# A change to a kernel

A Trainium2 kernel in raw Bass. Each change is traced through the code before it is run; then its result is given, and at the end why.

## The inputs

From the reference program:

~~~python
kernel_name = 'mk_adaln_attn_ffn_d2_seqx_r4_e9ee0b'
~~~

The reference program's inputs, by name, type and shape:

~~~text
x: float32 [32, 64, 256]
itok_B_0_7: int32 [32]
itok_B_0_2: int32 [32]
itok_B_0_8: int32 [32]
L0_cond_weight: float32 [8, 256, 256]
L0_cond_bias: float32 [8, 256]
L0_attn_wqkv: float32 [256, 3072]
L0_attn_wo: float32 [1024, 256]
L0_cond2_Wi0: float32 [5, 256, 1024]
L0_cond2_Wi1: float32 [5, 256, 1024]
L0_cond2_Wo: float32 [5, 1024, 256]
L0_cond2_sWi0: float32 [256, 1024]
L0_cond2_sWi1: float32 [256, 1024]
L0_cond2_sWo: float32 [1024, 256]
L0_cond2_g0: float32 [512, 256]
L0_cond2_g1: float32 [256, 2]
L0_ffn_router_weight: float32 [8, 256]
L0_ffn_router_bias: float32 [8]
L0_ffn_gate_up_proj: float32 [8, 1024, 256]
L0_ffn_gate_up_proj_bias: float32 [8, 1024]
L0_ffn_down_proj: float32 [8, 256, 512]
L0_ffn_down_proj_bias: float32 [8, 256]
L1_cond_wi: float32 [1024, 256]
L1_cond_wo: float32 [256, 1024]
L1_cond_common_wi_a: float32 [16, 256]
L1_cond_common_wi_b: float32 [1024, 16]
L1_cond_common_wo_a: float32 [16, 1024]
L1_cond_common_wo_b: float32 [256, 16]
L1_cond_experts_wi_a: float32 [8, 16, 256]
L1_cond_experts_wi_b: float32 [8, 1024, 16]
L1_cond_experts_wo_a: float32 [8, 16, 1024]
L1_cond_experts_wo_b: float32 [8, 256, 16]
L1_attn_W_attn: float32 [768, 256]
L1_attn_b_attn: float32 [768]
L1_attn_W_proj: float32 [256, 256]
L1_attn_b_proj: float32 [256]
L1_cond2_W1: float32 [10, 256, 64]
L1_cond2_b1: float32 [10, 64]
L1_cond2_W2: float32 [10, 64, 256]
L1_cond2_b2: float32 [10, 256]
L1_cond2_gamma: float32 [10, 256]
L1_cond2_beta: float32 [10, 256]
L1_ffn_W: float32 [256, 256]
L1_ffn_b: float32 [256]
L1_ffn_V_r: float32 [256, 32]
L1_ffn_C: float32 [256, 32]
~~~

## The kernel

This version passes the check below. Parts that the changes do not touch are left out, as marked.

~~~python
from contextlib import ExitStack
import numpy as np
import concourse.bass as bass
from concourse import mybir
F32 = mybir.dt.float32
F32R = mybir.dt.float32r
I32 = mybir.dt.int32
ALU = mybir.AluOpType
ACT = mybir.ActivationFunctionType
AX = mybir.AxisListType
P = 128
B, S, D = 32, 64, 256
N = B * S
KT = D // P
PAIRS = N // P
TB = 512
NTB = N // TB
HEADS = 16
HD0 = 64
HD1 = D // HEADS
QF = HEADS * HD0
# ... lines 22 to 25 left out
SLOTS = 4
BLOCKS = (B + E2 * (SLOTS - 1)) // SLOTS
EM, IM = 8, 512
# ... lines 29 to 35 left out
def bcast(ap, axis, n):
    ap = ap.unsqueeze(axis)
    shape = list(ap.shape)
    shape[axis] = n
    return ap.to_broadcast(shape)
def wait(eng, sem, value):
    if isinstance(value, int) and value <= 0:
        return
    eng.wait_ge(sem, value)
def live(p):
    return not isinstance(p, int) or 0 <= p < PAIRS
LEAD, TAIL = 3, 3
def pipeline(eng, step):
    for i in range(-2, LEAD):
        step(i, i % 2)
    trips = (PAIRS - 2 - LEAD) // 2
    with eng.Fori(0, trips) as t:
        for u in range(2):
            step(t * 2 + (LEAD + u), (LEAD + u) % 2)
    for i in range(LEAD + 2 * trips, PAIRS + TAIL):
        step(i, i % 2)
# ... lines 57 to 59 left out
        def sb(name, shape, dt=F32, c=ctx, side=None):
            return c.enter_context(nc.sbuf_tensor(name, shape, dt, side=side))
        def sem(name, kept=False):
            s = nc.alloc_semaphore(name=name)
            if not kept:
                used.append(s)
            return s
# ... lines 67 to 70 left out
        used = []
        banks = [ctx.enter_context(nc.psum_tensor(f"bank{k}", [P, 512], F32)) for k in range(8)]
        xT = sb("xT", [P, KT, N + SLOTS * S])
        ident = sb("ident", [P, P])
        mask = sb("mask", [P, S])
# ... lines 76 to 107 left out
            zT = sb("zT", [P, KT, N], F32, c0, "right")
# ... lines 109 to 118 left out
    for dst, name, done in zip(w, ("c2_Wi0", "c2_Wi1", "c2_Wo"), sems):
        sp.dma_start(dst[:, :, :], io[name][bass.ds(e, 1), :, :].rearrange("e (k p) n -> p (e k) n", p=P)).then_inc(done, 16)
def attention0(nc, io, banks, sb0, sem, xT, ident, mask, cols, samp, samp_i, oh_sub, oh_lora, oh_lang,
               oh_lang10, slot_sample, block_expert, b_ws, b_w):
    with ExitStack() as c:
        def sb(name, shape, dt=F32):
            return sb0(name, shape, dt, c)
# ... lines 126 to 137 left out
        rc = [sb(f"rc{k}", [P, 512]) for k in range(2)]
        rs = [sb(f"rs{k}", [P, 512]) for k in range(2)]
        qk = [sb(f"qk{k}", [P, 2 * QF]) for k in range(2)]
        v = [sb(f"v{k}", [P, QF]) for k in range(2)]
        qT = sb("qT", [P, HEADS // 2, P])
        kpad = sb("kpad", [P, HEADS // 2, 2, P])
        sc = sb("sc", [P, HEADS, S])
        ex = sb("ex", [P, HEADS, S])
        mx = sb("mx", [P, HEADS])
        sm = sb("sm", [P, HEADS])
        ri = sb("ri", [P, HEADS])
        pr = sb("pr", [P, HEADS, P])
        prT = sb("prT", [P, HEADS, P])
        ctxT = sb("ctxT", [P, QF // P, P])
# ... lines 152 to 186 left out
        with nc.Block() as block:
# ... lines 188 to 195 left out
                def step(i, par):
                    p = i + 2
                    if not live(p):
                        return
                    wait(sp, a_cond, p - 1)
                    for s in range(2):
                        e = sp.value_load(samp_i[0:1, 0, bass.ds(p * 2 + s, 1)], min_val=0, max_val=E0 - 1)
                        sp.dma_start(wsub[par][:, s, :, :], io["c0_wT"][bass.ds(e, 1), :, :].rearrange(
                            "e (k p) o -> p (e k) o", p=P)).then_inc(a_w[par], 16)
                    if isinstance(p, int) and p == 0:
                        for n in range(3):
                            sp.dma_start(w3[n], io["a0_wqkv"][:, n * QF:(n + 1) * QF].rearrange(
                                "(k p) n -> p k n", p=P)).then_inc(a_w3[n], 16)
                        sp.dma_start(wo[:, :, :], io["a0_wo"].rearrange("(k p) n -> p k n", p=P)).then_inc(a_wo, 16)
                        for n in rt:
                            sp.dma_start(rt[n][:], io["rt_" + n]).then_inc(a_route, 16)
# ... lines 212 to 223 left out
                def step(i, par):
                    if isinstance(i, int) and i == 0:
                        pool.wait_ge(a_whi, 3)
                        pool.tensor_tensor(w3_2[2][1][:, :, :], w3[2], w3_2[2][0][:, :, :].bitcast(F32),
                                           ALU.subtract).then_inc(a_wvlo, 1)
                    p = i + 2
                    if live(p):
                        wait(pool, a_cond, p - 1)
                        pool.tensor_copy(xs[par][:, :, :], xT[:, :, bass.ds(p * P, P)]).then_inc(a_xs, 1)
                    for half in range(2):
                        if live(i):
                            if half == 0:
                                wait(pool, a_tq_ready, 4 * (i - 2) + 4)
                            for c2 in range(2):
                                n = 4 * i + 2 * half + c2
                                wait(pool, a_rope, n + 1)
                                ch = 2 * half + c2
                                pool.tensor_tensor(qk[par][:, ch * 512:(ch + 1) * 512], rc[c2][:, :],
                                                   rs[c2][:, :], ALU.add).then_inc(a_add, 1)
                        if half == 0 and live(i - 2):
                            wait(pool, a_rec, i - 1)
                            if isinstance(i, int) and i == 2:
                                pool.wait_ge(a_zero, 3)
                            wait(pool, a_tp_ready, 4 * (i - 3) + 4)
                            if live(i):
                                pool.wait_ge(a_add, 4 * i + 2)
                            if live(i + 2):
                                pool.wait_ge(a_xs, i + 3)
                            pool.tensor_tensor(pr[0:S, :, 0:S], ex[0:S, :, :], bcast(ri[0:S, :], 2, S), ALU.mult).then_inc(a_p0, 1)
                            pool.wait_ge(a_p0, i - 1)
                            pool.tensor_tensor(pr[S:P, :, S:P], ex[S:P, :, :], bcast(ri[S:P, :], 2, S), ALU.mult).then_inc(a_p, 1)
                            pool.wait_ge(a_p, i - 1)
# ... lines 256 to 420 left out
            def _(dve):
# ... lines 422 to 456 left out
                    then(dve.tensor_tensor(hit[:, :, :], hit[:, :, :], rt["sm"][:, :, :], ALU.mult))
# ... lines 458 to 476 left out
                def step(i, par):
# ... lines 478 to 512 left out
                    if live(i - 1):
                        p = i - 1
                        wait(dve, a_exp, p)
                        for f in range(4):
                            dve.wait_ge(a_s_ready, 4 * p + f + 1)
                            for s in range(2):
                                rows = slice(S * s, S * s + S)
                                last = dve.tensor_tensor(
# ... lines 521 to 532 left out
    return t if isinstance(t, bass.AP) else t[tuple(slice(None) for _ in t.shape)]
# ... lines 534 to 537 left out
def gated_ffn(nc, io, banks, sb0, sem, xT, eo, sT, slot_sample, block_expert, ws, b_w, g_w, g_in):
    with ExitStack() as c:
        def sb(name, shape, dt=F32):
            return sb0(name, shape, dt, c)
        SW = SLOTS * S
# ... lines 543 to 558 left out
        def piece(t, q):
            w = t[q // 2]
            half = w.shape[1] // 2
            return w[:, (q % 2) * half:(q % 2 + 1) * half, :]
        with nc.Block() as block:
# ... lines 564 to 580 left out
            def _(pool):
                def gather(v):
                    for j in range(SLOTS):
                        s = pool.value_load(slot_sample[0:1, bass.ds(v * SLOTS + j, 1)], min_val=0, max_val=B + SLOTS - 1)
                        last = pool.tensor_copy(xg[:, :, j * S:(j + 1) * S], xT[:, :, bass.ds(s * S, S)])
# ... lines 586 to 698 left out
            def _(dve):
# ... lines 700 to 703 left out
                def scatter(u, par, j):
# ... lines 705 to 708 left out
                    for o in range(KT):
                        last = dve.tensor_copy(eo[:, o, bass.ds(s * S, S)], banks[4 + 2 * par + o][:, j * S:(j + 1) * S])
                    if j == SLOTS - 1:
                        last.then_inc(b_o, 1)
                def store(u, par, j):
# ... lines 714 to 716 left out
                    for o in range(KT):
                        last = dve.tensor_copy(sT[:, o, bass.ds((u - BLOCKS) * SW, SW)], banks[4 + 2 * par + o][:, 0:SW])
# ... lines 719 to 769 left out
def mix(nc, io, banks, sb0, sem, eo, sT, hh, hl, lgT, weights, g_w, g_in):
    ws, wh, wl, m_w, m_whi, m_wlo = weights
    with ExitStack() as c:
        def sb(name, shape, dt=F32):
            return sb0(name, shape, dt, c)
# ... lines 775 to 779 left out
        zs = sb("zs", [P, B])
# ... lines 781 to 794 left out
        with nc.Block() as block:
# ... lines 796 to 832 left out
            def _(act):
# ... lines 834 to 840 left out
                for t in range(NTB):
                    act.wait_ge(g_l, t + 1)
                    last = act.activation(lgT[:, t * TB:(t + 1) * TB], banks[2 + t][0:EM, :], ACT.Copy)
# ... lines 844 to 874 left out
def mixture(nc, io, banks, sb0, sem, hh, hl, lgT, ident, weights, acc):
    ws, wh, wl, m_w, m_whi, m_wlo = weights
    with ExitStack() as c:
        def sb(name, shape, dt=F32):
            return sb0(name, shape, dt, c)
# ... lines 880 to 900 left out
        def steps(two_experts, eng, peel=0):
            two_experts(0)
            with eng.Fori(1, EM // 2 - peel) as t:
                two_experts(t)
            for t in range(EM // 2 - peel, EM // 2):
                two_experts(t)
        def last(t, par):
            return isinstance(t, int) and t * 2 + par == EM - 1
        with nc.Block() as block:
# ... lines 910 to 917 left out
            def _(pe):
# ... lines 919 to 927 left out
                def bias(tb):
                    pe.wait_ge(m_ct, 2 if tb == 0 else PAIRS // 4)
                    wait(pe, m_b, 2 * (tb - 1))
                    for b in range(2):
                        for tt in range(2):
                            at = (4 * tb + 2 * b + tt) * P
# ... lines 934 to 945 left out
                def down(n, par, wpar, b):
                    pe.wait_ge(m_al, n * JT + JT)
                    wait(pe, m_d, 2 * (n - 2) + b + 1)
                    for tt in range(2):
                        at = (2 * b + tt) * P
# ... lines 951 to 988 left out
            def _(act):
# ... lines 990 to 994 left out
                def two_experts(t):
                    for par in range(2):
                        for tb in range(NTB):
                            n = (t * 2 + par) * NTB + tb
                            for j in range(JT):
# ... lines 1000 to 1008 left out
                                if isinstance(m, int) and 3 <= m < 3 + NTB:
                                    act.wait_ge(m_b_ready, m - 2)
                                    for b in range(2):
                                        at = 4 * (m - 3) + 2 * b
# ... lines 1013 to 1026 left out
            def _(dve):
# ... lines 1028 to 1070 left out
                def add_down(e, n, tb, b):
# ... lines 1072 to 1075 left out
                    for tt in range(2):
                        t = 4 * tb + 2 * b + tt
                        last = dve.scalar_tensor_tensor(
# ... lines 1079 to 1109 left out
def attention1_tensors(sb, sem, c):
    w = {n: sb("n_" + n, s, F32, c) for n, s in dict(
        wat=[P, KT, 3 * D], bv=[P, D], wp=[P, KT, D], bp=[P, KT],
        bat=[P, 4],
        fac=[P, 2, S],
        hm=[P, P // HD1]).items()}
# ... lines 1116 to 1123 left out
def lora_ffn(nc, io, banks, sb0, sem, xT, zT, acc, ident, oh_lora, n_w, n_in):
    with ExitStack() as c:
        def sb(name, shape, dt=F32):
            return sb0(name, shape, dt, c)
# ... lines 1128 to 1153 left out
        FW, FO = KT * 2, FT // 2
# ... lines 1155 to 1168 left out
        def steps(two, eng):
            two(0)
            with eng.Fori(1, NTB // 2) as t:
                two(t)
        def first(u):
            return isinstance(u, int) and u == 0
        with nc.Block() as block:
            @block.sync
            def _(sp):
                sp.dma_start(eia[:, :, :], io["l_eiaT"].rearrange("(k p) n -> p k n", p=P)).then_inc(l_e[0], 16)
                sp.dma_start(eib[:, :], io["l_eibT"]).then_inc(l_e[1], 16)
                for dst, name in ((cia, "l_cia"), (cib, "l_cibT"), (coa, "l_coa"), (cob, "l_cobT")):
                    sp.dma_start(dst[:, :], io[name]).then_inc(l_small, 16)
# ... lines 1182 to 1187 left out
            def _(pe):
# ... lines 1189 to 1197 left out
                for n in range(FW + FO):
# ... lines 1199 to 1204 left out
                    else:
                        for g in range(2):
                            at = (2 * (n - FW) + g) * P
                            mm = pe.matmul(banks[4 + n % 4][:, g * D:(g + 1) * D], coa[:, at:at + P], cob[:, :],
# ... lines 1209 to 1219 left out
                def up(u, f):
                    m = FT * u + f
                    if isinstance(m, int) and m < 2:
                        pe.wait_ge(l_lowl, m + 1)
                    wait(pe, l_hl, m - 1)
                    at = bass.ds(u * TB, TB)
                    for k in range(KT):
                        mm3(pe, banks[f % 2][:, :], [w[:, k, f * P:(f + 1) * P] for w in wi2],
                            [x[:, k, at] for x in x2], k == 0, False)
                    if f == 0 and isinstance(u, int):
                        pe.wait_ge(l_lowl, u + 1)
                    mm3(pe, banks[f % 2][:, :], [w[:, f * P:(f + 1) * P] for w in eib2], [x[:, at] for x in low2],
                        False, True).then_inc(l_h_ready, 1)
                def second(u, par, f):
                    pe.wait_ge(l_hl, FT * u + (f + 1))
                    if f == 0:
                        if isinstance(u, int) and u < 2:
# ... lines 1237 to 1265 left out
                steps(two, pe)
# ... lines 1267 to 1269 left out
            def _(pool):
                for n, (src, (hi, lo), _) in enumerate(pieces):
                    pool.wait_ge(l_wh, n + 1)
                    pool.tensor_tensor(whole(lo), src, whole(hi).bitcast(F32), ALU.subtract).then_inc(l_wl, 1)
            @block.scalar
            def _(act):
                def split(n):
# ... lines 1277 to 1281 left out
                    act.activation(whole(hi), src, ACT.Copy).then_inc(l_wh, 1)
                for n in range(XN):
# ... lines 1284 to 1286 left out
                    act.activation(x_piece(x2[0], n), x_piece(xT, n), ACT.Copy).then_inc(l_xh, 1)
                for n in range(2, 2 + FW + FO):
                    split(n)
                for t in range(NTB):
                    act.wait_ge(l_low, t + 1)
                    act.activation(low2[0][:, t * TB:(t + 1) * TB], low[t % 2][:, :], ACT.Copy).then_inc(l_lowh, 1)
                split(2 + FW + FO)
                split(3 + FW + FO)
                def lowo_hi(u):
                    act.wait_ge(l_lo, u + 1)
                    wait(act, l_o_ready, u)
                    act.activation(lowo2[0][:, :], low[0][:, :], ACT.Copy).then_inc(l_loh, 1)
# ... lines 1299 to 1306 left out
                steps(two, act)
                lowo_hi(NTB - 1)
            @block.vector
            def _(dve):
                def x_lo(n):
                    dve.wait_ge(l_xh, n + 1)
                    dve.tensor_tensor(x_piece(x2[1], n), x_piece(xT, n), x_piece(x2[0], n).bitcast(F32),
                                      ALU.subtract).then_inc(l_xl, 1)
                for n in range(XN):
                    dve.wait_ge(l_s_ready, n + 1)
                    at = x_piece(xT, n)
                    dve.tensor_tensor(at, banks[n % 4][:, :], at, ALU.add).then_inc(l_x, 1)
# ... lines 1319 to 1321 left out
                for n in range(FW + FO):
# ... lines 1323 to 1327 left out
                    at = fold((wi, wo), n)
# ... lines 1329 to 1331 left out
                    dve.scalar_tensor_tensor(at, bank, 2.0, at, ALU.mult, ALU.add).then_inc(l_f, 1)
                for t in range(NTB):
# ... lines 1334 to 1336 left out
                    dve.tensor_tensor(by(low[t % 2][:, :]), by(banks[t][:, :]),
                                      bcast(oh_lora[:, t * (TB // S):(t + 1) * (TB // S)], 2, S), ALU.mult).then_inc(l_low, 1)
                    dve.wait_ge(l_lowh, t + 1)
                    at = slice(t * TB, (t + 1) * TB)
                    dve.tensor_tensor(low2[1][:, at], low[t % 2][:, :], low2[0][:, at].bitcast(F32),
                                      ALU.subtract).then_inc(l_lowl, 1)
                def mask(u, par):
# ... lines 1344 to 1347 left out
                    dve.tensor_tensor(by(low[0][:, :]), by(banks[2 + par][:, :]),
                                      bcast(oh_lora[:, bass.ds(u * (TB // S), TB // S)], 2, S), ALU.mult).then_inc(l_lo, 1)
                def lowo_lo(u):
                    dve.wait_ge(l_loh, u + 1)
                    dve.tensor_tensor(lowo2[1][:, :], low[0][:, :], lowo2[0][:, :].bitcast(F32),
                                      ALU.subtract).then_inc(l_lol, 1)
                def store(u, par):
                    dve.wait_ge(l_o_ready, u + 1)
                    for o in range(KT):
                        last = dve.tensor_copy(zT[:, o, bass.ds(u * TB, TB)], banks[4 + 2 * par + o][:, :])
                    last.then_inc(l_o, 1)
                def two(t):
                    for par in range(2):
                        u = t * 2 + par
                        for f in range(FT):
                            if f == 1 and not first(u):
                                lowo_lo(u - 1)
                            dve.wait_ge(l_hh, FT * u + (f + 1))
                            dve.scalar_tensor_tensor(hid2[f % 2][1][:, :], banks[f % 2][:, :], 0.0,
                                                     hid2[f % 2][0][:, :].bitcast(F32), ALU.max, ALU.subtract).then_inc(l_hl, 1)
                            if f == 0 and not first(u):
                                mask(u - 1, 1 - par)
                            if f == 2 and not first(u):
                                store(u - 1, 1 - par)
                steps(two, dve)
                mask(NTB - 1, 1)
                lowo_lo(NTB - 1)
                store(NTB - 1, 1)
def attention1(nc, io, banks, sb0, sem, xT, zT, ident, mask, n_w, n_in, f_w, f_in):
# ... lines 1377 to 1563 stand in the diff
        wt=[P, KT, D], vr=[32, D], ct=[32, D], fb=[P, KT], ones=[P, P]).items()}
    return w, sem("f_in")
def load_adapter(sp, io, w, f_in):
    for n, name in (("b1", "f_b1"), ("vr", "f_vrT"), ("ct", "f_cT"), ("fb", "f_b"), ("ones", "f_ones")):
        sp.dma_start(w[n][:, :], io[name]).then_inc(f_in, 16)
    sp.dma_start(w["tab"][:, :, :], io["f_tab"]).then_inc(f_in, 16)
    for n, name in (("w1", "f_w1"), ("w2", "f_w2"), ("wt", "f_wT")):
        sp.dma_start(w[n][:, :, :], io[name].rearrange("(k p) n -> p k n", p=P)).then_inc(f_in, 16)
def adapter_ffn(nc, io, banks, sb0, sem, xT, oh_lang, oh_lang10, out, w, f_in):
    with ExitStack() as c:
        def sb(name, shape, dt=F32):
            return sb0(name, shape, dt, c)
        def halves(name, shape):
            return [sb(f"f_{name}_{part}", shape, F32R) for part in ("hi", "lo")]
        FB = 256
        NB = N // FB
        BS = FB // S
        b1, w2, tab, wt, vr, ct, fb, ones = (w[n] for n in ("b1", "w2", "tab", "wt", "vr", "ct", "fb", "ones"))
        ones_r = sb("f_ones_r", [P, P], F32R)
        w1_2, w2_2, wt_2 = (halves(n, list(w[n].shape)) for n in ("w1", "w2", "wt"))
        ps = sb("f_ps", [P, 3, KT, B])
        x2 = [halves(f"x{k}", [P, KT, FB]) for k in range(2)]
        h = [sb(f"f_h{k}", [P, FB]) for k in range(LT)]
# ... lines 1587 to 1603 left out
        def steps(eng, step):
            for i in range(4):
                step(i, i % 2)
            with eng.Fori(2, NB // 2) as t:
                for par in range(2):
                    step(t * 2 + par, par)
            for i in range(NB, NB + 3):
                step(i, i % 2)
        def on(i):
            return not isinstance(i, int) or 0 <= i < NB
        def tokens(i):
            return bass.ds(i * FB, FB)
        def by(ap):
            return ap.rearrange("p k (b n) -> p k b n", n=S)
        def of(what, i):
            return bcast(ps[:, what, :, bass.ds(i * BS, BS)], 3, S)
        def both(bank):
            return bank[:, :].rearrange("p (k n) -> p k n", k=KT)
        with nc.Block() as block:
            @block.sync
            def _(sp):
                def step(i, par):
                    if on(i - 3):
                        sp.wait_ge(f_o, i - 2)
                        sp.dma_start(out[:, tokens(i - 3)].rearrange("(k p) n -> p k n", p=P),
                                     xT[:, :, tokens(i - 3)]).then_inc(f_st, 16)
                steps(sp, step)
                sp.wait_ge(f_st, 16 * NB)
            @block.tensor
            def _(pe):
                pe.wait_ge(f_in, 144)
                for k in range(KT):
                    mm = pe.matmul(banks[7][:, k * D:(k + 1) * D], vr[:, k * P:(k + 1) * P], ct[:, :], start=True, stop=True)
                mm.then_inc(f_w_ready, 1)
                for what in range(3):
                    for k in range(KT):
                        at = (what * KT + k) * B
                        mm = pe.matmul(banks[6][:, at:at + B], tab[:, what, k * P:(k + 1) * P], oh_lang10[:, :],
# ... lines 1642 to 1657 left out
                def step(i, par):
                    if on(i):
                        if isinstance(i, int) and i == 0:
# ... lines 1661 to 1664 left out
                    if on(i - 1):
# ... lines 1666 to 1671 left out
                    if on(i - 3):
                        pe.wait_ge(f_nl, i - 2)
                        if isinstance(i, int) and i < 5:
# ... lines 1675 to 1682 left out
                    if on(i):
                        if isinstance(i, int) and i == 0:
# ... lines 1685 to 1687 left out
                    if on(i - 1):
# ... lines 1689 to 1692 left out
                    if on(i):
                        adapter(i, par, 1)
                steps(pe, step)
            @block.scalar
            def _(act):
                act.wait_ge(f_in, 144)
                def x_hi(i, par):
                    wait(act, f_a_ready, i - 1)
                    act.activation(x2[par][0][:, :, :], xT[:, :, tokens(i)], ACT.Copy).then_inc(f_xh, 1)
                x_hi(0, 0)
                act.activation(w1_2[0][:, :, :], w["w1"][:, :, :], ACT.Copy).then_inc(f_whi, 1)
                act.activation(w2_2[0][:, :, :], w2[:, :, :], ACT.Copy).then_inc(f_whi, 1)
                act.activation(ones_r[:, :], ones[:, :], ACT.Copy)
                act.wait_ge(f_w, 1)
                act.activation(wt_2[0][:, :, :], wt[:, :, :], ACT.Copy).then_inc(f_whi, 1)
# ... lines 1708 to 1711 left out
                def h_hi(i, j):
                    act.wait_ge(f_hm, LT * i + (j + 1))
                    act.activation(h2[j][0][:, :], h[j][:, :], ACT.Copy).then_inc(f_hh, 1)
                def step(i, par):
                    if on(i):
                        relu(i, 0, par)
                        relu(i, 1, par)
                        h_hi(i, 0)
                    if on(i - 1):
                        act.wait_ge(f_r, i)
                        wait(act, f_m_ready, i - 1)
                        act.activation(r2[0][:, :, :], r[1 - par][:, :, :], ACT.Copy).then_inc(f_rh, 1)
                    if on(i):
                        for j in range(2, LT):
                            relu(i, j, par)
                            h_hi(i, j - 1)
                    if on(i - 1):
                        act.wait_ge(f_c, i)
                        wait(act, f_v_ready, i - 1)
                        act.activation(sq[:, :, :], r[1 - par][:, :, :], ACT.Square).then_inc(f_sq, 1)
                    if on(i):
                        h_hi(i, LT - 1)
                        if on(i + 1):
                            x_hi(i + 1, 1 - par)
                    if on(i - 1):
                        act.wait_ge(f_var, i)
                        act.activation(sd[:, :], sd[:, :], ACT.Sqrt).then_inc(f_sd, 1)
                    if on(i - 2):
                        act.wait_ge(f_be, i - 1)
                        wait(act, f_o_ready, i - 2)
                        act.activation(n2[0][:, :, :], nm[par][:, :, :], ACT.Copy).then_inc(f_nh, 1)
                steps(act, step)
            @block.gpsimd
            def _(pool):
                def x_lo(i, par):
                    pool.wait_ge(f_xh, i + 1)
                    pool.tensor_tensor(x2[par][1][:, :, :], xT[:, :, tokens(i)], x2[par][0][:, :, :].bitcast(F32),
                                       ALU.subtract).then_inc(f_xl, 1)
                def mask(i, j):
                    pool.wait_ge(f_h, LT * i + (j + 1))
                    hj = h[j][:, :].rearrange("p (b n) -> p b n", n=S)
                    pool.tensor_tensor(hj, hj, bcast(oh_lang[:, j, bass.ds(i * BS, BS)], 2, S), ALU.mult).then_inc(f_hm, 1)
                def step(i, par):
                    if on(i):
                        for j in range(LT):
                            mask(i, j)
                    if on(i - 2):
                        at = by(nm[par][:, :, :])
                        pool.wait_ge(f_n, i - 1)
                        pool.tensor_tensor(at, at, of(1, i - 2), ALU.mult).then_inc(f_g, 1)
                        pool.wait_ge(f_g, i - 1)
                        pool.tensor_tensor(at, at, of(2, i - 2), ALU.add).then_inc(f_be, 1)
                    if on(i):
                        wait(pool, f_r, i)
                        if isinstance(i, int) and i == 0:
                            pool.wait_ge(f_t, 1)
                        pool.tensor_tensor(by(xb[:, :, :]), by(xT[:, :, tokens(i)]), of(0, i), ALU.add).then_inc(f_xb, 1)
                        if on(i + 1):
                            x_lo(i + 1, 1 - par)
# ... lines 1771 to 1773 left out
            def _(dve):
# ... lines 1775 to 1792 left out
                def step(i, par):
# ... lines 1794 to 1813 left out
                    if on(i - 1):
                        at = r[1 - par][:, :, :]
# ... lines 1816 to 1821 left out
                    if on(i - 3):
                        dve.wait_ge(f_o_ready, i - 2)
                        for k in range(KT):
                            at = xT[:, k, tokens(i - 3)]
                            last = dve.scalar_tensor_tensor(at, banks[7 - par][:, k * FB:(k + 1) * FB], fb[:, k:k + 1], at,
# ... lines 1827 to 1835 left out
def constants():
    f = np.float32
    pos = np.arange(S, dtype=f)
    half = HD0 // 2
# ... lines 1840 to 1915 left out
~~~

## The check

Each version is built for the chip and then run in the instruction-level simulator with its race detector on. The run must end, and the outputs must be finite and agree with the reference within bounds. A version can fail by a data race, a semaphore race, a deadlock, NaN or inf, wrong values, a read of memory that it has not written, or a refusal by the build. The simulator fills memory that was never written with NaN and refuses most reads of bytes that still belong to an earlier tile.

## Change 1, to the kernel above

~~~diff
--- before.py
+++ after.py
@@ -1377,187 +1377,225 @@
     with ExitStack() as c:
         def sb(name, shape, dt=F32):
             return sb0(name, shape, dt, c)
-        HT = P // HD1
+        HG = 4
+        VW = HD1 + 1
         wat, bat, bv, fac, hm, wp, bp = (n_w[n] for n in ("wat", "bat", "bv", "fac", "hm", "wp", "bp"))
-        zs = [sb(f"zs{k}", [P, KT, P]) for k in range(2)]
+        ident_r = sb("n_ident_r", [P, P], F32R)
+        mask_r = sb("n_mask_r", [P, 2 * HG, S], F32R)
+        hm4 = sb("n_hm4", [P, HG])
         qT = [sb(f"qT{k}", [P, 2, P]) for k in range(2)]
         kT = [sb(f"kT{k}", [P, 2, P]) for k in range(2)]
-        kpad = [sb(f"k1pad{k}", [P, 2, HT, P]) for k in range(2)]
-        v = [sb(f"vp{k}", [P, HEADS, 32]) for k in range(2)]
-        sc = sb("sc1", [P, HEADS, S])
-        ex = [sb(f"ex1_{k}", [P, HEADS, S]) for k in range(2)]
-        mx = sb("mx1", [P, HEADS])
-        sm = sb("sm1", [P, HEADS])
-        ri = sb("ri1", [P, HEADS])
-        pr = [sb(f"pr1_{k}", [P, HEADS, P]) for k in range(2)]
-        prT = sb("prT1", [P, HEADS, P])
-        ctxT = sb("ctxT1", [P, 2, P])
-        n_zero, n_zs, n_qk_ready, n_qk, n_kp, n_v_ready, n_v = (sem(n) for n in (
-            "n_zeroed", "n_z_staged", "n_qk_ready", "n_qk_scaled", "n_k_spread", "n_v_ready", "n_v_copied"))
-        n_s_ready, n_s, n_mx, n_sub, n_exp, n_sum, n_rec, n_p0, n_p, n_tp_ready, n_tp, n_c_ready, n_c, n_o_ready, n_o = (
-            sem(n) for n in ("n_s_ready", "n_s_masked", "n_max", "n_subtracted", "n_exp", "n_sum", "n_recip", "n_probs_half", "n_probs",
-                             "n_trp_ready", "n_trp_copied", "n_ctx_ready", "n_ctx_copied", "n_out_ready", "n_out_added"))
+        kpad = [sb(f"k1pad{k}", [P, 2, HG, P]) for k in range(2)]
+        vb = [sb(f"vb{k}", [P, 2, HEADS // 2, 2, VW]) for k in range(2)]
+        sc = sb("sc1", [P, 2, 512])
+        ex = sb("ex1", [P, 2, 512])
+        mx = sb("mx1", [P, 2, HEADS // 2])
+        rc = sb("rc1", [P, HEADS])
+        prT = sb("prT1", [P, 2, 4, P])
+        cx = sb("cx1", [P, HEADS, HD1])
+        ctxT = sb("ctxT1", [P, KT, P])
+        n_zero, n_const, n_hm, n_qk_ready, n_qk, n_kp, n_v_ready, n_v = (sem(n) for n in (
+            "n_zeroed", "n_mask_rounded", "n_head_mask", "n_qk_ready", "n_qk_scaled", "n_k_spread", "n_v_ready", "n_v_copied"))
+        n_s_ready, n_mx, n_s, n_exp, n_tp_ready, n_tp, n_c_ready, n_rec, n_c, n_ct_ready, n_ct, n_o_ready, n_o = (
+            sem(n) for n in ("n_s_ready", "n_max", "n_subtracted", "n_exp", "n_trp_ready", "n_trp_copied", "n_ctx_ready",
+                             "n_recip", "n_ctx_normed", "n_trc_ready", "n_trc_copied", "n_out_ready", "n_out_added"))
+        def on(p):
+            return 0 <= p < PAIRS
+        def steps(step):
+            for i in range(-2, PAIRS + 1):
+                step(i)
+        def half(s):
+            return slice(S * s, S * s + S)
         with nc.Block() as block:
             @block.sync
             def _(sp):
                 load_adapter(sp, io, f_w, f_in)
             @block.gpsimd
             def _(pool):
-                for t in v + pr:
-                    pool.memset(t[:, :, :], 0.0).then_inc(n_zero, 1)
+                for t in vb:
+                    pool.memset(t[:, :, :, :, :], 0.0).then_inc(n_zero, 1)
+                pool.wait_ge(n_zero, 2)
+                for t in vb:
+                    for k in range(2):
+                        pool.memset(t[half(k), :, :, k, HD1:VW], 1.0).then_inc(n_zero, 1)
                 pool.wait_ge(n_in, 112)
-                def step(i, par):
-                    if live(i - 2):
-                        if isinstance(i, int) and i == 2:
-                            pool.wait_ge(n_zero, 4)
-                        wait(pool, n_tp_ready, 4 * (i - 3) + 4)
-                        if live(i - 1):
-                            pool.wait_ge(n_kp, i)
-                        pool.wait_ge(n_rec, i - 1)
-                        pool.tensor_tensor(pr[par][0:S, :, 0:S], ex[par][0:S, :, :], bcast(ri[0:S, :], 2, S),
-                                           ALU.mult).then_inc(n_p0, 1)
-                        pool.wait_ge(n_p0, i - 1)
-                        pool.tensor_tensor(pr[par][S:P, :, S:P], ex[par][S:P, :, :], bcast(ri[S:P, :], 2, S),
-                                           ALU.mult).then_inc(n_p, 1)
-                        pool.wait_ge(n_p, i - 1)
-                    if live(i):
-                        wait(pool, n_s_ready, 4 * (i - 1))
-                        pool.wait_ge(n_qk, i + 1)
+                pool.tensor_tensor(hm4[:, :], hm[:, 0:HG], hm[:, HG:2 * HG], ALU.add).then_inc(n_hm, 1)
+                pool.wait_ge(n_hm, 1)
+                def step(i):
+                    p = i + 2
+                    if on(p):
+                        pool.wait_ge(n_qk, p + 1)
+                        wait(pool, n_s_ready, 2 * (p - 1))
                         for t in range(2):
-                            last = pool.tensor_tensor(kpad[par][:, t, :, :], bcast(kT[par][:, t, :], 1, HT),
-                                                      bcast(hm[:, :], 2, P), ALU.mult)
+                            last = pool.tensor_tensor(kpad[p % 2][:, t, :, :], bcast(kT[p % 2][:, t, :], 1, HG),
+                                                      bcast(hm4[:, :], 2, P), ALU.mult)
                         last.then_inc(n_kp, 1)
-                pipeline(pool, step)
+                steps(step)
             @block.tensor
             def _(pe):
                 pe.wait_ge(n_in, 112)
-                def step(i, par):
-                    if live(i - 1):
-                        p = i - 1
-                        pe.wait_ge(n_kp, p + 1)
-                        for f in range(4):
-                            if f == 2:
-                                wait(pe, n_v, i - 1)
-                                for k in range(KT):
-                                    mm = pe.matmul(banks[2][:, 0:D], zs[1 - par][:, k, :], wat[:, k, 2 * D:3 * D], start=k == 0,
-                                                   stop=k == KT - 1)
-                                mm.then_inc(n_v_ready, 1)
-                            wait(pe, n_s, 4 * p + f - 1)
-                            pe.matmul(banks[4 + f % 2][:, :], qT[1 - par][:, f // 2, :],
-                                      kpad[1 - par][:, f // 2, 4 * (f % 2):4 * (f % 2) + 4, :], start=True, stop=True).then_inc(n_s_ready, 1)
-                    if live(i - 3):
-                        p = i - 3
-                        pe.wait_ge(n_c, p + 1)
-                        wait(pe, n_o, p)
-                        for o in range(KT):
-                            for k in range(KT):
-                                mm = pe.matmul(banks[0][:, o * P:(o + 1) * P], wp[:, k, o * P:(o + 1) * P], ctxT[:, k, :],
-                                               start=k == 0, stop=k == KT - 1)
-                        mm.then_inc(n_o_ready, 1)
-                    if live(i + 1):
-                        pe.wait_ge(n_zs, i + 2)
-                        wait(pe, n_qk, i + 1)
-                        for t in range(4):
-                            for k in range(KT):
-                                mm = pe.matmul(banks[1][:, t * P:(t + 1) * P], wat[:, k, t * P:(t + 1) * P], zs[1 - par][:, k, :],
-                                               start=k == 0, stop=k == KT - 1)
+                def scores(p):
+                    pe.wait_ge(n_kp, p + 1)
+                    if p == 0:
+                        pe.wait_ge(n_const, 2)
+                    for j in range(2):
+                        wait(pe, n_s, 2 * (p - 1) + j + 1)
+                        pe.matmul(banks[2 + j][:, :], ident_r[:, :], mask_r[:, :, :], start=True, stop=False)
+                    for t in range(2):
+                        for s in range(2):
+                            for j in range(2):
+                                mm = pe.matmul(banks[2 + j][half(s), t * 256:(t + 1) * 256], qT[p % 2][half(j), t, half(s)],
+                                               kpad[p % 2][half(j), t, :, half(s)], start=False, stop=t == 1)
+                                if t == 1 and s == 1:
+                                    mm.then_inc(n_s_ready, 1)
+                def values(p):
+                    wait(pe, n_v, p)
+                    for s in range(2):
+                        for k in range(KT):
+                            for h in range(2):
+                                at = 2 * D + HD1 * h
+                                w = wat[:, k, 2 * D:3 * D].rearrange("p (g h d) -> p g h d", h=2, d=HD1)[:, :, h, :]
+                                mm = pe.matmul(banks[0][half(h), s * P:(s + 1) * P],
+                                               zT[:, k, p * P + S * s:p * P + S * s + S], w, start=k == 0, stop=k == KT - 1)
+                    mm.then_inc(n_v_ready, 1)
+                def qk(p, t0):
+                    if t0 == 0:
+                        wait(pe, n_qk, p)
+                        wait(pe, n_ct, p - 2)
+                    for t in range(t0, t0 + 2):
+                        for k in range(KT):
+                            mm = pe.matmul(banks[1][:, t * P:(t + 1) * P], wat[:, k, t * P:(t + 1) * P],
+                                           zT[:, k, p * P:(p + 1) * P], start=k == 0, stop=k == KT - 1)
+                    if t0 == 2:
                         mm.then_inc(n_qk_ready, 1)
-                    if live(i - 2):
-                        p = i - 2
-                        pe.wait_ge(n_p, p + 1)
-                        for f in range(4):
-                            wait(pe, n_tp, 4 * p + f - 1)
-                            for j in range(4):
-                                mm = pe.transpose(banks[6 + f % 2][:, j * P:(j + 1) * P], pr[par][:, 4 * f + j, :], ident[:, :])
-                            mm.then_inc(n_tp_ready, 1)
-                    if live(i - 2):
-                        p = i - 2
-                        pe.wait_ge(n_tp, 4 * p + 4)
-                        for t in range(2):
-                            for q in range(4):
-                                for s in range(2):
-                                    h = 8 * t + 2 * q + s
-                                    mm = pe.matmul(banks[3][32 * q:32 * q + 32, t * P:(t + 1) * P], v[par][:, h, :],
-                                                   prT[:, h, :], start=s == 0, stop=s == 1)
+                def probs_transposed(p, j):
+                    pe.wait_ge(n_exp, 2 * p + j + 1)
+                    wait(pe, n_tp, 2 * (p - 1) + j + 1)
+                    for m in range(4):
+                        mm = pe.transpose(banks[4 + j][:, m * P:(m + 1) * P], ex[:, j, m * P:(m + 1) * P], ident[:, :])
+                    mm.then_inc(n_tp_ready, 1)
+                def context(p, j):
+                    pe.wait_ge(n_tp, 2 * p + j + 1)
+                    if j == 0:
+                        pe.wait_ge(n_v, p + 1)
+                        wait(pe, n_c, p)
+                    for m in range(4):
+                        g = 4 * (m // 2) + 2 * j + m % 2
+                        for s in range(2):
+                            mm = pe.matmul(banks[6][half(s), g * 2 * VW:(g + 1) * 2 * VW], prT[:, j, m, half(s)],
+                                           vb[p % 2][:, s, g, :, :], start=True, stop=True)
+                    if j == 1:
                         mm.then_inc(n_c_ready, 1)
-                pipeline(pe, step)
+                def context_transposed(p):
+                    pe.wait_ge(n_c, p + 1)
+                    wait(pe, n_qk, min(p + 3, PAIRS))
+                    for k in range(KT):
+                        mm = pe.transpose(banks[1][:, k * P:(k + 1) * P], cx[:, 8 * k:8 * k + 8, :], ident[:, :])
+                    mm.then_inc(n_ct_ready, 1)
+                def project(p):
+                    pe.wait_ge(n_ct, p + 1)
+                    wait(pe, n_o, p)
+                    for o in range(KT):
+                        for k in range(KT):
+                            mm = pe.matmul(banks[7][:, o * P:(o + 1) * P], wp[:, k, o * P:(o + 1) * P], ctxT[:, k, :],
+                                           start=k == 0, stop=k == KT - 1)
+                    mm.then_inc(n_o_ready, 1)
+                def step(i):
+                    if on(i):
+                        scores(i)
+                    if on(i - 1):
+                        context_transposed(i - 1)
+                    if on(i):
+                        values(i)
+                    if on(i + 2):
+                        qk(i + 2, 0)
+                    if on(i):
+                        probs_transposed(i, 0)
+                    if on(i + 2):
+                        qk(i + 2, 2)
+                    if on(i - 1):
+                        project(i - 1)
+                    if on(i):
+                        probs_transposed(i, 1)
+                        for j in range(2):
+                            context(i, j)
+                steps(step)
             @block.scalar
             def _(act):
-                def step(i, par):
-                    if live(i + 1):
-                        wait(act, n_v_ready, i)
-                        act.activation(zs[1 - par][:, :, :], zT[:, :, bass.ds((i + 1) * P, P)], ACT.Copy).then_inc(n_zs, 1)
-                    if live(i - 2):
-                        p = i - 2
-                        for f in range(4):
-                            act.wait_ge(n_tp_ready, 4 * p + f + 1)
-                            act.activation(prT[:, 4 * f:4 * f + 4, :], banks[6 + f % 2][:, :].rearrange(
-                                "p (t n) -> p t n", n=P), ACT.Copy).then_inc(n_tp, 1)
-                    if live(i - 1):
-                        act.wait_ge(n_sub, i)
-                        wait(act, n_p, i - 2)
-                        act.activation(ex[1 - par][:, :, :], sc[:, :, :], ACT.Exp).then_inc(n_exp, 1)
-                    if live(i - 2):
-                        act.wait_ge(n_c_ready, i - 1)
-                        act.activation(ctxT[:, :, :], banks[3][:, 0:2 * P].rearrange("p (t n) -> p t n", n=P),
-                                       ACT.Copy).then_inc(n_c, 1)
-                pipeline(act, step)
+                act.activation(ident_r[:, :], ident[:, :], ACT.Copy).then_inc(n_const, 1)
+                act.activation(mask_r[:, :, :], bcast(mask[:, :], 1, 2 * HG), ACT.Copy).then_inc(n_const, 1)
+                def step(i):
+                    if on(i - 1):
+                        p = i - 1
+                        act.wait_ge(n_ct_ready, p + 1)
+                        wait(act, n_o_ready, p)
+                        act.activation(ctxT[:, :, :], banks[1][:, 0:D].rearrange("p (k n) -> p k n", k=KT),
+                                       ACT.Copy).then_inc(n_ct, 1)
+                    if on(i):
+                        for j in range(2):
+                            act.wait_ge(n_s, 2 * i + j + 1)
+                            wait(act, n_tp_ready, 2 * (i - 1) + j + 1)
+                            act.activation(ex[:, j, :], sc[:, j, :], ACT.Exp).then_inc(n_exp, 1)
+                            act.wait_ge(n_tp_ready, 2 * i + j + 1)
+                            wait(act, n_c_ready, i)
+                            act.activation(prT[:, j, :, :], banks[4 + j][:, :].rearrange("p (m n) -> p m n", n=P),
+                                           ACT.Copy).then_inc(n_tp, 1)
+                steps(step)
             @block.vector
             def _(dve):
                 dve.wait_ge(n_in, 112)
-                def step(i, par):
-                    if live(i - 2):
-                        p = i - 2
-                        dve.wait_ge(n_exp, p + 1)
-                        wait(dve, n_p, p)
-                        dve.tensor_reduce(sm[:, :], ex[par][:, :, :], AX.X, ALU.add).then_inc(n_sum, 1)
-                        dve.wait_ge(n_sum, p + 1)
-                        dve.reciprocal(ri[:, :], sm[:, :]).then_inc(n_rec, 1)
-                    if live(i - 1):
-                        p = i - 1
-                        wait(dve, n_exp, p)
-                        for f in range(4):
-                            dve.wait_ge(n_s_ready, 4 * p + f + 1)
-                            for s in range(2):
-                                rows = slice(S * s, S * s + S)
-                                last = dve.tensor_tensor(
-                                    sc[rows, 4 * f:4 * f + 4, :],
-                                    banks[4 + f % 2][rows, :].rearrange("p (h n) -> p h n", n=P)[:, :, S * s:S * s + S],
-                                    bcast(mask[rows, :], 1, 4), ALU.add)
-                            last.then_inc(n_s, 1)
-                        dve.wait_ge(n_s, 4 * p + 4)
-                        dve.tensor_reduce(mx[:, :], sc[:, :, :], AX.X, ALU.max).then_inc(n_mx, 1)
-                        dve.wait_ge(n_mx, p + 1)
-                        dve.tensor_tensor(sc[:, :, :], sc[:, :, :], bcast(mx[:, :], 2, S), ALU.subtract).then_inc(n_sub, 1)
-                    if live(i - 1):
-                        dve.wait_ge(n_v_ready, i)
-                        if isinstance(i, int) and i == 1:
-                            dve.wait_ge(n_zero, 2)
-                        for s in range(2):
-                            vv = v[1 - par][:, s:HEADS:2, HD1 * s:HD1 * s + HD1]
+                def softmax(p, j):
+                    dve.wait_ge(n_s_ready, 2 * p + j + 1)
+                    at = banks[2 + j][:, :].rearrange("p (h n) -> p h n", n=S)
+                    dve.tensor_reduce(mx[:, j, :], at, AX.X, ALU.max).then_inc(n_mx, 1)
+                    dve.wait_ge(n_mx, 2 * p + j + 1)
+                    wait(dve, n_exp, 2 * (p - 1) + j + 1)
+                    dve.tensor_tensor(sc[:, j, :].rearrange("p (h n) -> p h n", n=S), at, bcast(mx[:, j, :], 2, S),
+                                      ALU.subtract).then_inc(n_s, 1)
+                def normalise(p):
+                    dve.wait_ge(n_c_ready, p + 1)
+                    at = banks[6][:, 0:HEADS * VW].rearrange("p (h d) -> p h d", d=VW)
+                    dve.reciprocal(rc[:, :], at[:, :, HD1:VW].rearrange("p h d -> p (h d)")).then_inc(n_rec, 1)
+                    dve.wait_ge(n_rec, p + 1)
+                    wait(dve, n_ct_ready, p)
+                    dve.tensor_tensor(cx[:, :, :], at[:, :, 0:HD1], bcast(rc[:, :], 2, HD1), ALU.mult).then_inc(n_c, 1)
+                def step(i):
+                    if on(i - 1):
+                        normalise(i - 1)
+                    if on(i):
+                        for j in range(2):
+                            softmax(i, j)
+                        dve.wait_ge(n_v_ready, i + 1)
+                        wait(dve, n_c_ready, i - 1)
+                        if i == 0:
+                            dve.wait_ge(n_zero, 6)
+                        for h in range(2):
                             last = dve.tensor_tensor(
-                                vv, banks[2][:, 0:D].rearrange("p (h s d) -> p h s d", s=2, d=HD1)[:, :, s, :],
-                                bv[:, :].rearrange("p (h s d) -> p h s d", s=2, d=HD1)[:, :, s, :], ALU.add)
+                                vb[i % 2][half(h), :, :, h, 0:HD1],
+                                banks[0][half(h), 0:D].rearrange("p (s g d) -> p s g d", s=2, d=HD1),
+                                bcast(bv[half(h), :].rearrange("p (g h d) -> p g h d", h=2, d=HD1)[:, :, h, :], 1, 2), ALU.add)
                         last.then_inc(n_v, 1)
-                    if live(i - 3):
-                        p = i - 3
-                        dve.wait_ge(n_o_ready, p + 1)
-                        for o in range(KT):
-                            at = xT[:, o, bass.ds(p * P, P)]
-                            last = dve.scalar_tensor_tensor(at, banks[0][:, o * P:(o + 1) * P], bp[:, o:o + 1], at,
-                                                            ALU.add, ALU.add)
-                        last.then_inc(n_o, 1)
-                    if live(i + 1):
-                        dve.wait_ge(n_qk_ready, i + 2)
-                        wait(dve, n_kp, i)
+                    if on(i + 2):
+                        p = i + 2
+                        dve.wait_ge(n_qk_ready, p + 1)
+                        wait(dve, n_s_ready, 2 * (p - 1))
+                        wait(dve, n_kp, p - 1)
                         for t in range(4):
-                            dst = (qT[1 - par] if t < 2 else kT[1 - par])[:, t % 2, :]
+                            dst = (qT if t < 2 else kT)[p % 2][:, t % 2, :]
                             last = dve.scalar_tensor_tensor(
                                 dst.rearrange("p (s n) -> p s n", s=2),
                                 banks[1][:, t * P:(t + 1) * P].rearrange("p (s n) -> p s n", s=2), bat[:, t:t + 1],
                                 bcast(fac[:, t // 2, :], 1, 2), ALU.add, ALU.mult)
                         last.then_inc(n_qk, 1)
-                pipeline(dve, step)
+                    if on(i - 1):
+                        p = i - 1
+                        dve.wait_ge(n_o_ready, p + 1)
+                        for o in range(KT):
+                            at = xT[:, o, p * P:(p + 1) * P]
+                            last = dve.scalar_tensor_tensor(at, banks[7][:, o * P:(o + 1) * P], bp[:, o:o + 1], at,
+                                                            ALU.add, ALU.add)
+                        last.then_inc(n_o, 1)
+                steps(step)
 def adapter_tensors(sb, sem, c):
     w = {n: sb("f_" + n, s, F32, c) for n, s in dict(
         w1=[P, KT, LANG * A2], b1=[P, LT], w2=[P, LT, D], tab=[LANG, 3, D],
~~~

### Trace

**Step 1. Hunks, in order.**
- Tensors: `zs`, `v`, `pr`, `sm` and `ri` go. `ident_r`, `mask_r` (F32R), `hm4`, `vb`, `rc` and `cx` come. `kpad` has HG=4, and `sc`, `ex`, `prT` have a bank axis j. Semaphores are renamed. `on`, `steps` and `half` are added, and the loop is fully unrolled for i=-2..16.
- pool: zeros and ones in `vb`, `hm4`, then `kpad`.
- PE: scores in banks 2/3, V in 0, q/k and context transposes in 1, probability transposes in 4/5, context in 6, projection in 7.
- ACT: rounded constants, `ctxT`, `ex`, `prT`.
- DVE: normalise, softmax, V, q/k scale, output add.

**Step 2. Space and removed waits.** Old `kpad` was 16384 B, `pr` 16384, `ex` 8192, `prT` 8192. New `kpad` is 8192, `vb` 2·2·8·2·17·4 = 4352, `ex` 4096, `prT` 4096, `mask_r` 2048, `ident_r` 512. The total shrinks by far. The removed `n_zs`, `n_sub`, `n_sum`, `n_p0` and `n_p` guarded buffers that are also gone. Matmuls now read `zT` directly, and nothing in this block writes `zT`.

**Step 3. Are the head indices right?** `hm4` adds columns g and 4+g, so on `half(j)` it selects head 8t+4j+g. Bank 2+j, columns t·256+g·64, holds that head. Each score matmul has K=64 at partition 0 or 64, output 64 partitions by 4·64=256 columns. Transpose chunk m holds column blocks 2m and 2m+1, which are heads 8(m//2)+4j+2(m%2)+{0,1}. The pair index is 4(m//2)+2j+m%2, exactly the code's `g`. After transposition the partitions are (head parity, key). `vb[half(h), :, :, h, 0:HD1]` holds V for parity h, and the other parity stays 0. The output is 64 by 34; 8·34 = 272 = `HEADS * VW`, inside a bank. V sits at s·128+g·16+d, matching `"p (s g d)"`.

**Step 4. Does the denominator come out right?** `vb[half(k), :, :, k, HD1:VW]` is 1.0, so column 16 of each head is the sum of exponentials over its own 64 keys. The maximum is subtracted first, so the sum is at least 1. `cx` = value / sum, and `cx[:, 8k:8k+8, :]` is feature chunk k, as `wp[:, k, ...]` expects. V bias is added before weighting, as before.

**Step 5. PSUM flags.** The mask matmul covers the whole bank with `start=True`. The score matmuls use `start=False`, so they add where bits are set. Columns for t=0 never get `stop`; the Trainium skill's PSUM page says `last_mm` has no observable effect on hardware. In `values` the two h groups interleave over k, but they lie on partitions 0–63 and 64–127, different quadrants, so neither `start` clears the other's bits. The s=1 start follows a finished s=0 group. Context matmuls are single and on disjoint columns. The two row tiles of scores go to separate banks 2 and 3, so the row-tile collision rule is respected. The mixed F32R then F32 accumulation lands as fp32 words.

**Step 6. Bank 1, shared by two uses.** Step i=0: `qk(2,0)` waits `n_qk`≥2. Step i=1: `context_transposed(0)` waits `n_qk`≥3, so the scale of pair 2 has read the bank. Then `qk(3,0)` waits `n_ct`≥1, after ACT's read. Middle i=7: transposition of pair 6 waits 9, and `qk(9,0)` waits `n_ct`≥7, the copy of pair 6. Last i=16: the wait is min(18,16)=16, which is reached. Both orders are closed.

**Step 7. Other banks.**
- Banks 2+j: PE waits `n_s` ≥ 2(p-1)+j+1, incremented by the subtract, which follows the reduce through `n_mx`.
- Bank 0: `n_v`≥p. Banks 4+j: `n_tp`≥2(p-1)+j+1. Bank 6: `n_c`≥p, after the reciprocal (`n_rec`) and the multiply. Bank 7: `n_o`≥p.

**Step 8. SBUF reuse.**
- `kpad[p%2]`: pool waits `n_s_ready`≥2(p-1), meaning scores 0..p-2 are complete; PE completes matmuls in program order.
- `qT` uses the same wait on DVE; `kT` uses `n_kp`≥p-1.
- `vb[i%2]`: `n_c_ready`≥i-1 covers context(i-2). The first write waits `n_zero`≥6 = 2+4 increments. The ones memsets wait for 2, so both zero fills have finished.
- `ex[:, j]`: `n_tp_ready`≥2(i-1)+j+1. `sc[:, j]`: `n_exp`. `prT`: `n_c_ready`≥i. `cx`: `n_ct_ready`≥p. `ctxT`: `n_o_ready`≥p.
- `mx` and `rc` rewrites follow their reads through the PE chain. `hm4` is waited through `n_hm`; `mask_r` and `ident_r` through `n_const`≥2.

**Step 9. Can the queues lock?** i=-2: qk(0), scale, kpad(0). i=-1: the same for pair 1. i=0: scores(0) needs `n_kp` 1; softmax(0,0) gives exp, then `probs_transposed(0,0)`. `qk(2,2)` precedes `probs_transposed(0,1)`, and ACT copies `prT` j=0 before exp j=1, which PE awaits. V(0) follows softmax on DVE, and `values(0)` was issued before the transposes. `context(0,1)` gives `n_c_ready`=1.
i=1: normalise(0), transposition, ACT's `ctxT`, `qk(3,0)`, then exp. ACT issues `ctxT` before exp, and its input never needs that exp. The `n_o_ready`≥i-1 it asks for is from the previous PE step. i=16: only pair 15's normalise, transpose, project and add remain. No cycle appears, and each semaphore has one producing engine.

**Step 10. Operand legality.** The V addition has three free dimensions, the same as `by(...)` with `of(...)` in the adapter. Each DVE op has at most one PSUM tensor. Pool touches no PSUM. The F32R matmul has both operands F32R, 512 columns. Two builder questions stay open: the merge `"p h d -> p (h d)"` with h stride 17 and d of size 1 (one stride of 17 describes it), and the three-dimensional `cx` slice in `transpose` (contiguous 128). The Trainium skill does not say how the builder treats them. The mask's values are in left-out lines; the product with the identity reproduces any finite mask up to F32R rounding.

**Step 11. Weighing.** No unordered access, cycle or index error was found. The riskiest new access is bank 1's double use, closed by `wait(pe, n_qk, min(p + 3, PAIRS))` and `wait(pe, n_ct, p - 2)`. The remainder is builder acceptance of the two views and the mask values. The forecast is a pass.

Verdict before the run: it passes the check (chance of passing: 82 in 100).

### Result

The version was refused by the build.

~~~text
ValueError: Tensor name 'rc1' already used (TensorDebugInfo(tensor_name='rc1', format='NC', shape=VecI64([128, 512])))
  line 115, in build_program: attention1(nc, io, banks, sb, sem, xT, zT, ident, mask, n_w, n_in, f_w, f_in)
  line 1393, in attention1: rc = sb("rc1", [P, HEADS])
  line 1379, in sb: return sb0(name, shape, dt, c)
  line 61, in sb: return c.enter_context(nc.sbuf_tensor(name, shape, dt, side=side))
~~~

## Trying a fix

The build refuses the second use of the tensor name `rc1`. The shape in the message, [128, 512], belongs to the first holder: `attention0` makes `rc = [sb(f"rc{k}", [P, 512]) for k in range(2)]`, so k=1 gives `rc1`. Change 1 adds `rc = sb("rc1", [P, HEADS])` to `attention1`, whose shape would be [128, 16]. The refusal shows that separate functions do not give separate names. The added line set the fault off. A repair has to give the reciprocal tensor an unused name. Renaming it in `attention1` touches only the new line and leaves the working `attention0` alone. No other printed tensor name clashes: `vb0`, `vb1`, `sc1`, `ex1` and `mx1` were created before the refused call, `prT1` and `ctxT1` were in the passing version, and `cx1` has no printed twin.

~~~diff
--- before.py
+++ after.py
@@ -1391,5 +1391,5 @@
         ex = sb("ex1", [P, 2, 512])
         mx = sb("mx1", [P, 2, HEADS // 2])
-        rc = sb("rc1", [P, HEADS])
+        rc = sb("n_rc", [P, HEADS])
         prT = sb("prT1", [P, 2, 4, P])
         cx = sb("cx1", [P, HEADS, HD1])
~~~

The name `n_rc` differs from every printed tensor and semaphore name, and the Python variable, shape and accesses stay as they were, so space and ordering are unchanged. The refusal came before any instruction of `attention1` was built, so it may hide another: the three-dimensional `cx` slice in `transpose`, the merged reciprocal input, the unstopped first half of the score columns, or `cx1` against a left-out name. A pass is still likelier. Chance of passing: 68 in 100.

The patched version failed with a data race.

~~~text
RaceCondition: Serialization hazard (Pool instruction with Q7 core 0 writing SBUF partitions 64-79 then Pool instruction with Q7 core 4 writing SBUF partitions 64-79): the earlier instruction is Pool instruction #418 and engine Pool is only synchronized with Pool instructions through #414 when the current instruction issues; two Q7 cores both reading, or both writing, the same 16 SBUF partitions at the same time can corrupt data and hang the Pool engine (seen on trn2 hardware). Make the Pool engine wait for the earlier instruction's completion before it issues the current one.
Earlier instruction:
I-11481 :  PL Memset out=[dt.float32@vb1_set+34849:[[544, 64], [34, 16]]] mode=Const constant=1065353216  update:S[n_zeroed]++1
Current instruction:
[cut]
~~~

### A second try, on top of the first

The name fault is gone: the build went through, and a Pool race that it hid now shows. The message is cut before the current instruction. The earlier one, #418, is the memset of 1.0 on `vb1`: offset 34849 is 64·544+33, so partition 64, k=1, column 16. Pool counts Q7 cores from the operand's start partition, so core 0 writes partitions 64-79 there. The next printed Pool compute is the added `hm4` add over all 128 partitions, where core 4 writes 64-79. Pool is synchronized through #414, the second zero fill, by `pool.wait_ge(n_zero, 2)`; the ones memsets are #415 to #418. The repair must wait for all four, 2+4 = 6 increments, before the add. The later `kpad` writes are full-width and follow that wait.

~~~diff
--- before.py
+++ after.py
@@ -1420,4 +1420,5 @@
                         pool.memset(t[half(k), :, :, k, HD1:VW], 1.0).then_inc(n_zero, 1)
                 pool.wait_ge(n_in, 112)
+                pool.wait_ge(n_zero, 6)
                 pool.tensor_tensor(hm4[:, :], hm[:, 0:HG], hm[:, HG:2 * HG], ALU.add).then_inc(n_hm, 1)
                 pool.wait_ge(n_hm, 1)
~~~

All six increments of `n_zero` come from Pool memsets issued before the new wait and depending on nothing later, so it is reachable and cannot lock. It finishes the half-width memsets before any full-width Pool write. The four ones memsets all map cores 0 to 3 and use each partition block with one core. Space is unchanged. What remains is a later fault in the scores, the shared banks or the values, which the early race would have hidden. Chance of passing: 77 in 100.

The patched version passed the check.

The run bears out both cures: `n_rc` lets the build finish, and the wait for 6 ends the Pool race. Both views that step 10 left open were accepted; the patched version was not run on a chip. The wait gives up only the overlap of the ones memsets with the `hm4` add. It could stand directly after the memset loop. The forecast's "before any full-width Pool write" is false: the two full-width zero fills come earlier; the later ones are ordered.

## Why change 1 failed

The deciding rule comes from the message: a tensor name given to `nc.sbuf_tensor` as here may be used once in the whole program, and ending the scope of an `ExitStack` does not free it. Both local `sb` helpers pass the string on without a prefix for the function. Before the change `attention1` had no tensor called `rc`; its reciprocals stood in `ri1`.

The race has its own rule, also stated by the checker: two Q7 cores may not both read, or both write, the same 16 partitions at once, and program order on Pool does not keep them apart. The cores are counted from the start partition of the operand, and the hazard is real on trn2. Before the change the Pool memsets of `attention1` all started at partition 0. The half-width multiplies did not, but each was followed by a wait on its own increment, `n_p0` or `n_p`. The change removed those waits with the multiplies and brought half-width memsets with none between them and the `hm4` add.

On a chip. The build refuses this version, so no program exists and nothing reaches a chip.

The trace in hindsight. No step checked tensor names. Step 1 lists that `rc` comes, and step 2 adds up only sizes. Step 10 left only the merged view and the `transpose` slice open as builder questions. Expanding `f"rc{k}"` for k = 0 and 1 would have shown the clash. The block already uses distinct names where tensors repeat: `sc1`, `mx1`, `prT1` and `k1pad{k}` beside `sc`, `mx`, `prT` and `kpad`. This hints that names are global.

The race was missed too. Step 8 orders the ones memsets after the zero fills and stops there. It has the DVE write wait for `n_zero`≥6 but does not ask what holds back Pool's own next operation, the `hm4` add. Step 11's "No unordered access" is therefore false.

The sizes in step 2 and the trips in step 6 hold on recount. One sentence of step 2 is false: the removed semaphores did not guard only buffers that are gone. The old `n_sub` guarded `sc` and the old `n_p` guarded the reuse of `ex`, and both buffers remain; `n_s` and `n_tp_ready` now carry their ordering. The old `n_p` wait on Pool also kept the half-width multiply apart from the full-width `kpad` write, and that role was not considered when half-width memsets came in.

To carry over. When a change adds named tensors in raw Bass, expand every formatted name in the whole program, including those in closed scopes, and compare the resulting strings. A suffix such as 1 can meet a numbered buffer of another block. When Pool operations start at different partitions, map each to its Q7 cores. Where different cores both read, or both write, the same 16 partitions and no wait yet orders the two operations, put one between them.
